# A change to a kernel

A Trainium2 kernel in raw Bass. Each change is traced through the code before it is run; then its result is given, and at the end why.

## The inputs

From the reference program:

~~~python
kernel_name = 'mk_vit_tower_d1_tok_img1024_r4_acc035'
~~~

The reference program's inputs, by name, type and shape:

~~~text
x: float32 [64, 3, 96, 96]
L0_tok_W1: float32 [768, 256]
L0_tok_b1: float32 [256]
L0_tok_W2: float32 [256, 256]
L0_tok_b2: float32 [256]
L0_attn_q_w: float32 [256, 256]
L0_attn_q_b: float32 [256]
L0_attn_k_w: float32 [256, 256]
L0_attn_k_b: float32 [256]
L0_attn_v_w: float32 [256, 256]
L0_attn_v_b: float32 [256]
L0_attn_o_w: float32 [256, 256]
L0_attn_o_b: float32 [256]
L0_ffn_task_ids: int32 [4]
L0_ffn_gw1: float32 [256, 512]
L0_ffn_gb1: float32 [512]
L0_ffn_gw2: float32 [512, 8]
L0_ffn_gb2: float32 [8]
L0_ffn_We1: float32 [8, 256, 512]
L0_ffn_be1: float32 [8, 512]
L0_ffn_We2: float32 [8, 512, 256]
L0_ffn_be2: float32 [8, 256]
L0_ffn_Ws1: float32 [256, 512]
L0_ffn_bs1: float32 [512]
L0_ffn_Ws2: float32 [512, 256]
L0_ffn_bs2: float32 [256]
~~~

## The kernel

This version passes the check below. Parts that the changes do not touch are left out, as marked.

~~~python
import concourse.bass as bass
from concourse import mybir
from contextlib import ExitStack
F32 = mybir.dt.float32
BF16 = mybir.dt.bfloat16
I32 = mybir.dt.int32
U32 = mybir.dt.uint32
ALU = mybir.AluOpType
ACT = mybir.ActivationFunctionType
AX = mybir.AxisListType
ds = bass.ds
P = 128
IMAGES, SEQ = 64, 36
D = 256
CD = D // P
KP = 768 // P
H, DH = 16, 16
HC = H // CD
HID = 512
CH = HID // P
E = 8
T = IMAGES * SEQ
NG = 3 * SEQ
GROUPS = -(-IMAGES // 3)
NL = T - (GROUPS - 1) * NG
ROW = D + 2
REGION = T + P
DUMMY = E * REGION
# ... lines 29 to 31 left out
C_ID = 0
C_MASK = C_ID + P
C_HEAD = C_MASK + NG
C_TRI = C_HEAD + HC
C_IOTA = C_TRI + P
C_BASE = C_IOTA + E
C_LT = C_BASE + E
# ... lines 39 to 45 stand in the diff
        self.g = turn * turns + r
        self.par = r % 2
        known = isinstance(self.g, int)
        self.exists = not known or 0 <= self.g < count
        self.n = NL if known and self.g == GROUPS - 1 else NG
    def use(self, slots):
        return self.turn * (self.turns // slots) + self.r // slots + 1
def wait(engine, semaphore, value):
    if isinstance(value, int) and value <= 0:
        return
    engine.wait_ge(semaphore, value)
def wait_alone(engine, semaphore, value):
    if isinstance(value, int) and value <= 0:
        return
    engine.wait_ge(semaphore, value)
    if not isinstance(value, int):
        engine.nop(nofuse=True)
def pipeline(engine, step, depth, count=GROUPS, turns=2):
    start = -(-(depth + 2) // turns) * turns
    stop = (count - 1) // turns * turns
    def run(turn, u):
        step(lambda s: Group(turns, turn + (u - s) // turns, (u - s) % turns, count))
    for t in range(start):
        run(t // turns, t % turns)
    with engine.Fori(start // turns, stop // turns) as turn:
        for u in range(turns):
            run(turn, u)
    for t in range(stop, count + depth):
        run(t // turns, t % turns)
def spread(ap, shape):
# ... lines 76 to 82 stand in the diff
        def sb(name, shape, dt=F32):
            return ctx.enter_context(nc.sbuf_tensor(name, shape, dt))
        def sem(name):
            return ctx.enter_context(nc.semaphore(name))
        const = sb("const", [P, C_N])
        ident = const[:, C_ID:C_ID + P]
        tri = const[:, C_TRI:C_TRI + P]
        ident_bf = sb("ident_bf", [P, NG], BF16)
        mask_bf = sb("mask_bf", [P, NG], BF16)
        ones = sb("ones", [P, P])
# ... lines 93 to 97 left out
        wo = sb("wo", [P, CD, D])
        gw1 = sb("gw1", [P, CD, HID])
# ... lines 100 to 111 stand in the diff
        xn2t_all = sb("xn2t_all", [P, CD, T])
        expo = sb("expo", [P, 1])
        arena = sb("arena", [P, E * CH * D + E * HID + E * D])
        we2 = arena[:, 0:E * CH * D]
        be1r = arena[:, E * CH * D:E * CH * D + E * HID]
        be2r = arena[:, E * CH * D + E * HID:]
# ... lines 118 to 130 left out
        def pair(*shape):
            return [piece(*shape), piece(*shape)]
        km = pair(CD * HC, NG)
        prob = piece(H, NG)
        prob_t = piece(H, NG)
# ... lines 136 to 141 stand in the diff
        tok = sb("tok", [P, D])
        stat = sb("stat", [P, 2, 6])
        mv = sb("mv", [P, 2, 2])
        rstd = sb("rstd", [P, 2, 1])
# ... lines 146 to 175 stand in the diff
        counts, ntile, start_t, end_t = (tf[:, i * E:(i + 1) * E] for i in range(4))
        wt = tf[:, 4 * E:5 * E]
# ... lines 178 to 190 left out
        xe = [late(ROW) for i in range(4)]
        xe_t = [late(CD, P) for i in range(2)]
        epre = late(HID)
        ehid = [late(HID) for i in range(2)]
# ... lines 195 to 214 stand in the diff
        @block.sync
        def _(sp):
            def load(dst, src, s, n=16):
                sp.dma_start(dst, src).then_inc(S[s], 16)
            load(w1, a["w1"], "w1_in")
            def load_patch(G):
                if not G.exists:
                    return
                wait(sp, S["emb_done"], G.g - 1)
# ... lines 224 to 227 left out
                dst = patch[G.par][:, :, 0:G.n]
                sp.dma_start(dst, src.rearrange("p (k n) -> p k n", k=KP)).then_inc(S[f"patch{G.par}_in"], 16)
            load_patch(Group(2, 0, 0, GROUPS))
# ... lines 231 to 237 stand in the diff
            load(wo[:], a["wo"], "wo_in")
# ... lines 239 to 245 left out
            load(gw2[:], a["gw2"], "gw2_in")
            load(ws1[:], a["ws1"], "ws1_in")
            load(ws2[:], a["ws2"], "ws2_in")
# ... lines 249 to 256 stand in the diff
            sp.wait_ge(S["tabled"], 1)
# ... lines 258 to 269 stand in the diff
            with sp.Fori(1, TILES // 4) as q:
# ... lines 271 to 274 left out
            sp.wait_ge(S["added"], 16 * TILES)
        @block.tensor
        def _(pe):
            mm = nc.tensor.matmul
# ... lines 279 to 301 left out
            def qkv(G):
                n = G.n
                pe.wait_ge(S["xnt_ready"], G.g + 1)
                wait(pe, S["k_ready"], G.g)
                wait(pe, S["xn2t_ready"], G.g - 1)
                for m in range(2 * CD):
                    for k in range(CD):
# ... lines 309 to 314 stand in the diff
            def scores(G):
# ... lines 316 to 318 left out
                for j in range(H // QUART):
                    wait(pe, S["probt_ready"], (G.g - 1) * 4 + j + 1)
# ... lines 321 to 325 left out
            def probs_t(G):
                n = G.n
                for j in range(H // QUART):
                    pe.wait_ge(S["exp_done"], G.g * 4 + j + 1)
# ... lines 330 to 333 left out
            def values(G):
                n = G.n
                pe.wait_ge(S["probt_ready"], G.g * 4 + 4)
# ... lines 337 to 355 stand in the diff
                for c in range(CD):
                    last = mm(bank[7][0:n, 0:D], att_t[:, c, 0:n], wo[:, c, :], start=c == 0, stop=c == CD - 1)
                last.then_inc(S["o_done"], 1)
# ... lines 359 to 364 stand in the diff
                last.then_inc(S["t3_done"], 1)
            def step_a(at):
# ... lines 367 to 374 stand in the diff
                    token(new)
                if old.exists:
# ... lines 377 to 381 left out
                if mid.exists:
# ... lines 383 to 388 stand in the diff
                pe.wait_ge(S[s], 16)
            pe.wait_ge(S["prep_dve"], 1)
            pipeline(pe, step_a, 2)
            def route_hidden(G):
                n = G.n
                wait(pe, S["gelu_done"], G.g - 1)
# ... lines 395 to 398 left out
                last.then_inc(S["gh_done"], 1)
# ... lines 400 to 416 stand in the diff
                    route_hidden(new)
# ... lines 418 to 434 stand in the diff
                for m in range(CH):
# ... lines 436 to 447 left out
            def step_c(at):
                if at(0).exists:
# ... lines 450 to 458 stand in the diff
            pe.wait_ge(S["late_in"], 48)
            pe.wait_ge(S["shgelu_done"], GROUPS)
            pe.wait_ge(S["acc_ready"], GROUPS)
            def expert_of(G):
                return pe.value_load(table[0:1, ds(G.g + TILES, 1)], min_val=0, max_val=E - 1)
            def rows_t(G):
                u4 = G.r
                wait(pe, S["xet_ready"], G.g - 1)
                pe.wait_ge(S[f"xe{u4}_in"], 16 * G.use(4))
# ... lines 468 to 471 left out
            def up(G):
# ... lines 473 to 478 left out
                last.then_inc(S["eh_done"], 1)
            def hidden_t(G):
                pe.wait_ge(S["egelu_done"], G.g + 1)
                wait(pe, S["eht_ready"], G.g - 1)
# ... lines 483 to 485 left out
                last.then_inc(S["eht_done"], 1)
# ... lines 487 to 493 stand in the diff
                last.then_inc(S["ey_done"], 1)
# ... lines 495 to 505 left out
        def _(act):
            def act_tanh(G):
                wait(act, S["silu_done"], G.g)
# ... lines 509 to 521 stand in the diff
                n = G.n
                act.wait_ge(S["pt_done"], G.g * 4 + j + 1)
                wait(act, S["pv_done"], G.g)
                nc.scalar.copy(prob_t[0:n, j * QUART:(j + 1) * QUART, 0:n], view(j, QUART, n)[0:n]).then_inc(
                    S["probt_ready"], 1)
            def act_xnt(G):
                act.wait_ge(S["t1_done"], G.g + 1)
                nc.scalar.copy(xn_t[:, :, 0:G.n], view(4, CD, G.n)).then_inc(S["xnt_ready"], 1)
# ... lines 530 to 532 left out
            def act_qk(G):
# ... lines 534 to 544 left out
                last.then_inc(S["k_ready"], 1)
            def step_a(at):
# ... lines 547 to 554 stand in the diff
                    act_exp(mid, 2)
# ... lines 556 to 560 left out
                if new.exists:
# ... lines 562 to 567 stand in the diff
            pipeline(act, step_a, 2)
            def act_gelu(G):
                n = G.n
                act.wait_ge(S["gh_done"], G.g + 1)
                wait(act, S["logit_done"], G.g - 1)
                for m in range(CH):
# ... lines 574 to 590 stand in the diff
                act.wait_ge(S["logit_done"], GROUPS)
# ... lines 592 to 596 left out
            def acc_store(G):
                act.wait_ge(S["acc_ready"], G.g + 1)
                act.dma_start(a["acc"][ds(G.g * NG, G.n), :], resid[0:G.n, ds(G.g * D, D)]).then_inc(S["acc_in"], 16)
            def step_c(at):
                if at(0).exists:
                    act_shared(at(0))
                if at(2).exists:
                    acc_store(at(2))
# ... lines 605 to 620 left out
        def _(dve):
            V = nc.vector
            dve.wait_ge(S["const_in"], 16)
            V.tensor_copy(ident_bf[:], const[:, C_ID:C_ID + NG])
# ... lines 625 to 632 stand in the diff
                dve.wait_ge(S["emb_done"], G.g + 1)
# ... lines 634 to 667 left out
            def dve_residual(G):
# ... lines 669 to 672 left out
                V.tensor_tensor(r, bank[7][0:n, 0:D], r, ALU.add).then_inc(S["x1_done"], 1)
                wait_alone(dve, S["x1_done"], G.g + 1)
                V.bn_stats(stat[0:n, 1, :], r).then_inc(S["ln2_stat"], 1)
                wait_alone(dve, S["ln2_stat"], G.g * 2 + 1)
                V.bn_aggr(mv[0:n, 1, :], stat[0:n, 1:2, :]).then_inc(S["ln2_stat"], 1)
            def dve_norm2(G):
                n = G.n
                dve.wait_ge(S["ln2_rstd"], G.g * 2 + 2)
                wait(dve, S["t3_done"], G.g)
# ... lines 682 to 700 stand in the diff
                if new.exists:
# ... lines 702 to 710 left out
                if new.exists:
                    dve_norm1(new)
# ... lines 713 to 791 stand in the diff
                done[0] += 1
                instruction.then_inc(st, 1)
                dve.wait_ge(st, done[0])
# ... lines 795 to 801 stand in the diff
            then(V.tensor_scalar(count_i[:, E:2 * E], count_i[:, E:2 * E], 7, None, ALU.logical_shift_right))
# ... lines 803 to 824 left out
            V.tensor_copy(table[:, :], table_f[:, 0:2 * TILES]).then_inc(S["tabled"], 1)
            def dve_shared(G):
                n = G.n
# ... lines 828 to 836 stand in the diff
                return dve.value_load(table[0:1, ds(G.g + TILES, 1)], min_val=0, max_val=E - 1)
            def dve_epre(G):
                e = expert_of(G)
                dve.wait_ge(S["eh_done"], G.g + 1)
                wait(dve, S["egelu_done"], G.g)
                V.tensor_tensor(epre[:, :], bank[2 + G.par][:, :], be1r[:, ds(e * HID, HID)], ALU.add).then_inc(
                    S["epre_done"], 1)
            def dve_eht(G):
# ... lines 845 to 862 stand in the diff
                    dve_ey(at(3))
                if at(2).exists:
                    dve_eht(at(2))
            dve.wait_ge(S["late_in"], 48)
            pipeline(dve, step_d, 3, TILES, 4)
        @block.gpsimd
# ... lines 869 to 876 stand in the diff
            G_.tensor_copy(pad[:, D:D + 1], const[:, C_PADT:C_PADT + 1]).then_inc(S["pad_set"], 1)
            pool.wait_ge(S["rows_in"], 16)
            def pool_rstd(G, i, stat_sem, steps, rstd_sem):
                n = G.n
                wait_alone(pool, S[stat_sem], (G.g + 1) * steps)
                G_.tensor_scalar(rstd[0:n, i, :], mv[0:n, i, 1:2], EPS, None, ALU.add).then_inc(S[rstd_sem], 1)
                pool.wait_ge(S[rstd_sem], G.g * 2 + 1)
                G_.tensor_tensor(rstd[0:n, i, :], rstd[0:n, i, :], expo[0:n, :], ALU.pow).then_inc(S[rstd_sem], 1)
# ... lines 885 to 892 left out
                G_.tensor_copy(routed[0:n, ds(G.g * D, D)], xn2[0:n, :]).then_inc(S["routed_ready"], 1)
                G_.tensor_tensor(r, r, bs2r[0:n, :], ALU.add).then_inc(S["pool_steps"], 1)
# ... lines 895 to 902 left out
            def step_a(at):
                new, old = at(0), at(2)
# ... lines 905 to 910 left out
                if new.exists:
# ... lines 912 to 942 stand in the diff
                    add_rows(at(3))
            pool.wait_ge(S["acc_in"], 16 * (GROUPS + 1))
            pipeline(pool, step_d, 3, TILES, 4)
            pool.wait_ge(S["added"], 16 * TILES)
def constants():
# ... lines 948 to 959 left out
    c[:, C_LT:C_LT + E * E] = (e[None] < e[:, None]).reshape(-1)
# ... lines 961 to 966 stand in the diff
    import concourse.bacc as bacc
    from concourse.bass_utils import run_bass_kernel_spmd
    x = {k.replace("L0_", ""): np.asarray(v) for k, v in inputs.items()}
    C, G, PS = 3, 6, 16
# ... lines 971 to 975 left out
    col = lambda v: v.reshape(-1, P).T
    arrays = {
# ... lines 978 to 990 left out
        "we2": x["ffn_We2"].reshape(E, CH, P, D).transpose(2, 0, 1, 3).reshape(P, -1),
# ... lines 992 to 999 stand in the diff
    a = {k[3:]: nc.dram_tensor(k, v.shape, F32, kind="ExternalInput").ap() for k, v in arrays.items()}
    a["slots"] = nc.dram_tensor("slots", [DUMMY + P, ROW], F32, kind="Internal").ap()
    a["acc"] = nc.dram_tensor("out_acc", [T + P, D], F32, kind="ExternalOutput").ap()
# ... lines 1003 to 1005 left out
~~~

## The check

Each version is built for the chip and then run in the instruction-level simulator with its race detector on. The run must end, and the outputs must be finite and agree with the reference within bounds. A version can fail by a data race, a semaphore race, a deadlock, NaN or inf, wrong values, a read of memory that it has not written, or a refusal by the build. The simulator fills memory that was never written with NaN and refuses most reads of bytes that still belong to an earlier tile. The race detector takes semaphore waits and drains, with what follows from them, as order. Queue order serves between TensorE's matmuls and transposes, except in the row-tile case below; on another engine it does not order a compute instruction's write after an earlier compute instruction's read, whatever the distance. It also counts as data races, when nothing orders them, two engines on one PSUM bank and 32-partition quadrant, reads included; two matmuls from different row tiles of one tiling mode into one bank and quadrant; and two Pool instructions in which different Q7 cores both read or both write the same 16 partitions, the cores being counted from each operand's start partition. A wait on an engine's compute instruction covers its earlier compute instructions. Most reads of SBUF or PSUM bytes last written under another tensor's name are refused, padding included.

## Change 1, to the kernel above

~~~diff
--- before.py
+++ after.py
@@ -39,7 +39,11 @@
 C_J = C_LT + E * E
 C_TOK = C_J + TILES * E
 C_PADT = C_TOK + GROUPS
-C_N = C_PADT + 1
+C_VALID = C_PADT + 1
+C_N = C_VALID + 1
+CHOOSE = 4
+ROUTE = 17
+VGAP = P - DH
 class Group:
     def __init__(self, turns, turn, r, count):
         self.turns, self.turn, self.r = turns, turn, r
@@ -76,7 +80,6 @@
     return ap.unsqueeze(1).broadcast_to(shape)
 def spread_in(ap, shape):
     return ap.unsqueeze(2).broadcast_to(shape)
-ROUTE, SLOT = 15, 4
 def vit_kernel(nc, a):
     ctx = ExitStack()
     with ctx:
@@ -100,12 +103,12 @@
         gw2 = sb("gw2", [P, CH, E])
         ws1 = sb("ws1", [P, CD, HID])
         ws2 = sb("ws2", [P, CH, D])
-        cols = sb("cols", [P, CD + 2 * CD + 2 * CH])
+        cols = sb("cols", [P, CD + 2 * CD + 2 * CH + 1])
         b1c, qkbc = cols[:, 0:CD], cols[:, CD:3 * CD]
-        gb1c, bs1c = cols[:, 3 * CD:3 * CD + CH], cols[:, 3 * CD + CH:]
-        rows = sb("rows", [P, 4 * D + E])
+        gb1c, bs1c = cols[:, 3 * CD:3 * CD + CH], cols[:, 3 * CD + CH:3 * CD + 2 * CH]
+        gb2c = cols[0:E, 3 * CD + 2 * CH:]
+        rows = sb("rows", [P, 4 * D])
         b2r, vbr, obr, bs2r = (rows[:, i * D:(i + 1) * D] for i in range(4))
-        gb2r = rows[:, 4 * D:]
         we1 = sb("we1", [P, E * CD * HID])
         resid = sb("resid", [P, GROUPS * D])
         routed = sb("routed", [P, GROUPS * D])
@@ -136,6 +139,7 @@
         diff = pair(QUART, NG)
         patch = pair(KP, NG)
         q_t = pair(CD, NG)
+        v_wide = pair(VGAP + H * P)
         pre = sb("pre", [P, CD, NG])
         tanh_h = sb("tanh_h", [P, CD, NG])
         silu = sb("silu", [P, CD, NG])
@@ -146,30 +150,36 @@
         xn = sb("xn", [P, D])
         xn_t = sb("xn_t", [P, CD, NG])
         k_t = sb("k_t", [P, CD, NG])
-        v_ext = [sb(f"v_ext{i}", [P, H, DH + 1]) for i in range(2)]
         smax = sb("smax", [P, QUART])
-        rsum = sb("rsum", [P, H, 1])
-        att = sb("att", [P, D])
+        rsum = sb("rsum", [P, H])
+        rsum_w = sb("rsum_w", [P, H, DH])
+        rsum_t = sb("rsum_t", [P, CD, NG])
         att_t = sb("att_t", [P, CD, NG])
         xn2 = sb("xn2", [P, D])
         gh = [wqk[:, i, 0:CH * NG].rearrange("p (c n) -> p c n", c=CH) for i in range(2)]
-        logit = sb("logit", [P, E])
-        top = sb("top", [P, E])
-        topi = sb("topi", [P, E], U32)
-        topf = sb("topf", [P, 2])
-        hot = [sb(f"hot{i}", [P, 2, E]) for i in range(2)]
-        chosen = [sb(f"chosen{i}", [P, E]) for i in range(2)]
-        before = [sb(f"before{i}", [P, E]) for i in range(2)]
-        slot_of = sb("slot_of", [P, E])
-        slot_tmp = sb("slot_tmp", [P, 2, E])
-        slot_f = sb("slot_f", [P, 2])
+        logit_t = [sb(f"logit_t{i}", [E, NG]) for i in range(2)]
+        at_ = [E * CH * D]
+        def batch(*shape):
+            n = GROUPS
+            for d in shape:
+                n *= d
+            v = arena[:, at_[0]:at_[0] + n]
+            at_[0] += n
+            if len(shape) == 1:
+                return v.rearrange("p (g e) -> p g e", g=GROUPS)
+            return v.rearrange("p (g k e) -> p g k e", g=GROUPS, k=shape[0])
+        logit, order = sb("logit", [P, E]), sb("order", [P, E])
+        whose = sb("whose", [P, E], U32)
+        top, chosen = batch(E), batch(E)
+        before = [batch(E) for i in range(2)]
+        place_of, num, den = batch(E), batch(E), batch(E)
+        topf, hot, hot_place = batch(2), batch(2, E), batch(2, E)
+        gsum = batch(1)
+        assert at_[0] <= E * CH * D + E * HID
+        slot_f = sb("slot_f", [P, GROUPS * 2])
+        gates = sb("gates", [P, GROUPS, 2])
+        count_all = sb("count_all", [P, E])
         slot_i = [sb(f"slot_i{i}", [P, 2], U32) for i in range(2)]
-        gap = sb("gap", [P, E])
-        half_tanh = sb("half_tanh", [P, E])
-        num = sb("num", [P, E])
-        den = sb("den", [P, E])
-        gsum = sb("gsum", [P, 1])
-        gates = [sb(f"gates{i}", [P, 2]) for i in range(2)]
         sent = [[sb(f"sent{k}{i}", [P, ROW]) for i in range(2)] for k in range(2)]
         pad = sb("pad", [P, ROW])
         tf = tokw[0:1, 0:8 * E + 5 * TILES * E]
@@ -195,20 +205,22 @@
         ehid_t = [late(CH, P) for i in range(2)]
         ey = late(D)
         eout = [late(D) for i in range(2)]
-        etok = [sb(f"etok{i}", [P, 1], U32) for i in range(2)]
+        etok = [sb(f"etok{i}", [P, 1], U32) for i in range(4)]
+        egate = [sb(f"egate{i}", [P, 1]) for i in range(4)]
         bank = [ctx.enter_context(nc.psum_tensor(f"bank{i}", [P, 512], F32)) for i in range(8)]
         def view(b, c, n):
             return bank[b][:, 0:c * NG].rearrange("p (c n) -> p c n", n=NG)[:, :, 0:n]
         S = {name: sem(name) for name in """
             const_in w1_in w2_in wqk_in wv_in wo_in cols_in rows_in gw1_in gw2_in ws1_in ws2_in we1_in late_in
-            patch0_in patch1_in prep_dve prep_steps before_set pool_steps
+            patch0_in patch1_in prep_dve prep_steps v_zeroed pool_steps
             emb_done pre_done tanh_done silu_done tok_done ln1_stat ln1_rstd ln1_done base_done t1_done xnt_ready
             qk_done v_done q_ready k_ready km_ready v_ready score_done smax_done diff_done exp_done pt_done
-            probt_ready pv_done rsum_done att_done t2_done attt_ready o_done x1_done ln2_stat ln2_rstd ln2_done
+            probt_ready pv_done rsum_done rt_done rt_ready attt_ready o_done x1_done ln2_stat ln2_rstd ln2_done
             t3_done xn2t_ready routed_ready
-            gh_done gelu_done logit_done route htanh_done rank_done scatter0 scatter1 slot_steps sent_ready totals_done table_steps tabled pad_set pads_in padacc_in
+            gh_done gelu_done logit_done logit_out logitt_done choose route htanh_done rank_done
+            scatter0 scatter1 sent_steps sent_ready totals_done table_steps tabled pad_set pads_in padacc_in
             sh_done shgelu_done so_done acc_ready acc_in
-            xe0_in xe1_in xe2_in xe3_in xet_done xet_ready eh_done epre_done egelu_done eht_done eht_ready
+            xe0_in xe1_in xe2_in xe3_in xet_done xet_ready meta_done eh_done epre_done egelu_done eht_done eht_ready
             ey_done eyb_done eout_ready ey_steps added out_done
         """.split()}
         block = ctx.enter_context(nc.Block())
@@ -231,7 +243,7 @@
             load(cols[:], a["cols"], "cols_in")
             load(const[:], a["const"], "const_in")
             load(w2, a["w2"], "w2_in")
-            load(rows[:], a["rows"].broadcast_to([P, 4 * D + E]), "rows_in")
+            load(rows[:], a["rows"].broadcast_to([P, 4 * D]), "rows_in")
             load_patch(Group(2, 0, 1, GROUPS))
             load(wqk[:], a["wqk"], "wqk_in")
             load(wv[:], a["wv"], "wv_in")
@@ -249,8 +261,6 @@
             load(we1[:], a["we1"], "we1_in")
             sp.wait_ge(S["pv_done"], GROUPS)
             load(we2, a["we2"], "late_in")
-            load(be1r, a["be1"].broadcast_to([P, E * HID]), "late_in")
-            load(be2r, a["be2"].broadcast_to([P, E * D]), "late_in")
             sp.wait_ge(S["pad_set"], 1)
             sp.dma_start(a["slots"][DUMMY:DUMMY + P, :], pad[:]).then_inc(S["pads_in"], 16)
             sp.dma_start(a["acc"][T:T + P, :], pad[:, 0:D]).then_inc(S["acc_in"], 16)
@@ -258,12 +268,17 @@
             for e in range(E):
                 c = sp.value_load(count_i[0:1, e:e + 1], min_val=0, max_val=T)
                 sp.dma_start(a["slots"][ds(c + e * REGION, P), :], pad[:]).then_inc(S["pads_in"], 16)
+            sp.wait_ge(S["tabled"], 1)
+            sp.wait_ge(S["sent_ready"], 1)
+            load(be1r, a["be1"].broadcast_to([P, E * HID]), "late_in")
+            load(be2r, a["be2"].broadcast_to([P, E * D]), "late_in")
             sp.wait_ge(S["pads_in"], 16 * (E + 1))
             sp.wait_ge(S["scatter0"], 16 * 2 * (GROUPS // 2))
             sp.wait_ge(S["scatter1"], 16 * 2 * (GROUPS // 2))
             def tile_load(j, u):
                 r = sp.value_load(table[0:1, ds(j, 1)], min_val=0, max_val=DUMMY)
-                wait(sp, S["added"], (j - 3) * 16)
+                wait(sp, S["xet_done"], j - 3)
+                wait(sp, S["meta_done"], j - 3)
                 sp.dma_start(xe[u], a["slots"][ds(r, P), :]).then_inc(S[f"xe{u}_in"], 16)
             for j in range(4):
                 tile_load(j, j)
@@ -309,6 +324,7 @@
                         last = mm(bank[6][:, m * NG:m * NG + n], wqk[:, k, m * P:(m + 1) * P], xn_t[:, k, 0:n],
                                   start=k == 0, stop=k == CD - 1)
                 last.then_inc(S["qk_done"], 1)
+                wait(pe, S["rt_ready"], G.g)
                 for k in range(CD):
                     last = mm(bank[5][0:n, 0:D], xn_t[:, k, 0:n], wv[:, k, :], start=k == 0, stop=k == CD - 1)
                 last.then_inc(S["v_done"], 1)
@@ -337,19 +353,21 @@
                 pe.wait_ge(S["v_ready"], G.g + 1)
                 wait(pe, S["x1_done"], G.g)
                 for h in range(H):
-                    last = mm(bank[7][0:n, h * (DH + 1):(h + 1) * (DH + 1)], prob_t[0:n, h, 0:n],
-                              v_ext[G.par][0:n, h, :], start=True, stop=True)
+                    at = VGAP + h * P - DH * (h % HC)
+                    c = h // HC
+                    last = mm(bank[7][:, c * NG:c * NG + n], v_wide[G.par][0:n, at:at + P], prob_t[0:n, h, 0:n],
+                              start=h % HC == 0, stop=h % HC == HC - 1)
                 last.then_inc(S["pv_done"], 1)
-            def att_trans(G):
-                n = G.n
-                pe.wait_ge(S["att_done"], G.g + 1)
-                wait(pe, S["xn2t_ready"], G.g)
+            def sums_t(G):
+                n = G.n
+                pe.wait_ge(S["rsum_done"], G.g * 3 + 3)
                 nxt = min(G.g + 2, GROUPS) if isinstance(G.g, int) else G.g + 2
-                pe.wait_ge(S["k_ready"], nxt)
+                pe.wait_ge(S["ln1_done"], nxt)
                 for c in range(CD):
-                    last = nc.tensor.transpose(bank[6][:, c * NG:c * NG + n], att[0:n, c * P:(c + 1) * P],
+                    last = nc.tensor.transpose(bank[5][:, c * NG:c * NG + n],
+                                               rsum_w[0:n, c * HC:(c + 1) * HC, :].rearrange("p h d -> p (h d)"),
                                                ident[0:n, 0:n])
-                last.then_inc(S["t2_done"], 1)
+                last.then_inc(S["rt_done"], 1)
             def project(G):
                 n = G.n
                 pe.wait_ge(S["attt_ready"], G.g + 1)
@@ -359,6 +377,9 @@
             def norm2_t(G):
                 n = G.n
                 pe.wait_ge(S["ln2_done"], G.g + 1)
+                nxt = min(G.g + 2, GROUPS) if isinstance(G.g, int) else G.g + 2
+                pe.wait_ge(S["k_ready"], nxt)
+                wait(pe, S["xn2t_ready"], G.g)
                 for c in range(CD):
                     last = nc.tensor.transpose(bank[6][:, c * NG:c * NG + n], xn2[0:n, c * P:(c + 1) * P],
                                                ident[0:n, 0:n])
@@ -367,8 +388,6 @@
                 new, mid, old = at(0), at(1), at(2)
                 if new.exists:
                     embed(new)
-                if old.exists:
-                    att_trans(old)
                 if mid.exists:
                     scores(mid)
                 if new.exists:
@@ -383,6 +402,8 @@
                     values(mid)
                 if old.exists:
                     norm2_t(old)
+                if mid.exists:
+                    sums_t(mid)
                 if new.exists:
                     qkv(new)
             for s in "w1_in const_in w2_in wqk_in wv_in wo_in".split():
@@ -400,17 +421,17 @@
             def route_logits(G):
                 n = G.n
                 pe.wait_ge(S["gelu_done"], G.g + 1)
-                wait(pe, S["route"], (G.g - 1) * ROUTE + 1)
+                wait(pe, S["logit_out"], G.g - 1)
                 for c in range(CH):
-                    last = mm(bank[2][0:n, 0:E], gh[G.par][:, c, 0:n], gw2[:, c, :], start=c == 0, stop=c == CH - 1)
+                    last = mm(bank[2 + G.par][0:E, 0:n], gw2[:, c, :], gh[G.par][:, c, 0:n], start=c == 0,
+                              stop=c == CH - 1)
                 last.then_inc(S["logit_done"], 1)
-            def route_rank(G):
-                n = G.n
-                pe.wait_ge(S["route"], G.g * ROUTE + 7)
-                wait(pe, S["slot_steps"], (G.g - 1) * SLOT + 1)
-                mm(bank[3][0:n, 0:E], tri[0:n, 0:n], chosen[G.par][0:n, :], start=True, stop=False)
-                mm(bank[3][0:n, 0:E], ones[:, 0:n], before[G.par][:, :], start=False, stop=True).then_inc(
-                    S["rank_done"], 1)
+            def logits_t(G):
+                n = G.n
+                wait(pe, S["choose"], (G.g - 2) * CHOOSE + 1)
+                wait_alone(pe, S["logit_out"], G.g + 1)
+                nc.tensor.transpose(bank[4 + G.par][0:n, 0:E], logit_t[G.par][:, 0:n], ident[0:E, 0:E]).then_inc(
+                    S["logitt_done"], 1)
             def step_b(at):
                 new, mid, old = at(0), at(1), at(2)
                 if new.exists:
@@ -418,17 +439,20 @@
                 if mid.exists:
                     route_logits(mid)
                 if old.exists:
-                    route_rank(old)
+                    logits_t(old)
             pe.wait_ge(S["gw1_in"], 16)
             pe.wait_ge(S["gw2_in"], 16)
-            pe.wait_ge(S["before_set"], 1)
             pe.wait_ge(S["xn2t_ready"], GROUPS)
             pe.wait_ge(S["probt_ready"], 4 * GROUPS)
             pipeline(pe, step_b, 2)
-            pe.wait_ge(S["slot_steps"], (GROUPS - 1) * SLOT + 1)
-            pe.wait_ge(S["route"], GROUPS * ROUTE)
-            mm(bank[3][0:1, 0:E], ones[:, 0:1], before[GROUPS % 2][:, :], start=True, stop=True).then_inc(
-                S["totals_done"], 1)
+            def rank():
+                pe.wait_ge(S["route"], 11)
+                ranks = bank[6][0:NG, 0:GROUPS * E]
+                mm(ranks, tri[0:NG, 0:NG], chosen[0:NG].rearrange("p g e -> p (g e)"), start=True, stop=False)
+                mm(ranks, ones[0:NG, 0:NG], before[1][0:NG].rearrange("p g e -> p (g e)"), start=False,
+                   stop=True).then_inc(S["rank_done"], 1)
+                mm(bank[7][0:1, 0:E], ones[0:NG, 0:1], count_all[0:NG, :], start=True, stop=True).then_inc(
+                    S["totals_done"], 1)
             def shared_hidden(G):
                 n = G.n
                 wait(pe, S["shgelu_done"], G.g - 1)
@@ -450,9 +474,12 @@
                     shared_hidden(at(0))
                 if at(1).exists:
                     shared_out(at(1))
+                if isinstance(at(0).g, int) and at(0).g == 2:
+                    rank()
             pe.wait_ge(S["ws1_in"], 16)
             pe.wait_ge(S["ws2_in"], 16)
             pe.wait_ge(S["gelu_done"], GROUPS)
+            pe.wait_ge(S["choose"], CHOOSE * GROUPS)
             pipeline(pe, step_c, 1)
             pe.wait_ge(S["tabled"], 1)
             pe.wait_ge(S["we1_in"], 16)
@@ -487,7 +514,7 @@
             def down(G):
                 e = expert_of(G)
                 pe.wait_ge(S["eht_ready"], G.g + 1)
-                wait(pe, S["ey_steps"], (G.g - 2) * 3 + 1)
+                wait(pe, S["ey_steps"], (G.g - 2) * 2 + 1)
                 for c in range(CH):
                     last = mm(bank[6 + G.par][:, 0:D], ehid_t[G.par][:, c, :], we2[:, ds(e * (CH * D) + c * D, D)],
                               start=c == 0, stop=c == CH - 1)
@@ -509,13 +536,14 @@
                 act.wait_ge(S["pre_done"], G.g + 1)
                 nc.scalar.activation(tanh_h[:, :, 0:G.n], pre[:, :, 0:G.n], ACT.Tanh, scale=0.5).then_inc(
                     S["tanh_done"], 1)
-            def act_attt(G):
-                act.wait_ge(S["t2_done"], G.g + 1)
-                nc.scalar.copy(att_t[:, :, 0:G.n], view(6, CD, G.n)).then_inc(S["attt_ready"], 1)
+            def act_rt(G):
+                act.wait_ge(S["rt_done"], G.g + 1)
+                nc.scalar.copy(rsum_t[:, :, 0:G.n], view(5, CD, G.n)).then_inc(S["rt_ready"], 1)
             def act_exp(G, j):
                 n = G.n
                 act.wait_ge(S["diff_done"], G.g * 4 + j + 1)
                 wait(act, S["pt_done"], (G.g - 1) * 4 + j + 1)
+                wait(act, S["rsum_done"], (G.g - 1) * 3 + 1)
                 nc.scalar.activation(prob[0:n, j * QUART:(j + 1) * QUART, 0:n], diff[j % 2][0:n, :, 0:n], ACT.Exp,
                                      scale=DH ** -0.5).then_inc(S["exp_done"], 1)
             def act_probt(G, j):
@@ -547,8 +575,6 @@
                 new, mid, old = at(0), at(1), at(2)
                 if new.exists:
                     act_tanh(new)
-                if old.exists:
-                    act_attt(old)
                 if mid.exists:
                     act_exp(mid, 0)
                     act_exp(mid, 1)
@@ -562,6 +588,8 @@
                     act_xnt(new)
                 if old.exists:
                     act_xn2t(old)
+                if mid.exists:
+                    act_rt(mid)
                 if new.exists:
                     act_qk(new)
             act.wait_ge(S["cols_in"], 16)
@@ -574,17 +602,12 @@
                     last = nc.scalar.activation(gh[G.par][:, m, 0:n], bank[G.par][:, m * NG:m * NG + n], ACT.Gelu,
                                                 bias=gb1c[:, m:m + 1])
                 last.then_inc(S["gelu_done"], 1)
-            def act_half_tanh(G):
-                n = G.n
-                act.wait_ge(S["route"], G.g * ROUTE + 9)
-                nc.scalar.activation(half_tanh[0:n, :], gap[0:n, :], ACT.Tanh, scale=0.5).then_inc(
-                    S["htanh_done"], 1)
             def step_b(at):
                 if at(0).exists:
                     act_gelu(at(0))
-                if at(1).exists:
-                    act_half_tanh(at(1))
             pipeline(act, step_b, 2)
+            act.wait_ge(S["route"], 10)
+            nc.scalar.activation(num[0:NG], num[0:NG], ACT.Tanh, scale=0.5).then_inc(S["htanh_done"], 1)
             def act_shared(G):
                 n = G.n
                 act.wait_ge(S["sh_done"], G.g + 1)
@@ -625,8 +648,6 @@
             V.tensor_copy(mask_bf[:], const[:, C_MASK:C_MASK + NG])
             dve.wait_ge(S["w2_in"], 16)
             V.tensor_scalar(w2, w2, 0.5, None, ALU.mult)
-            V.memset(v_ext[0][:, :, DH:DH + 1], 1.0)
-            V.memset(v_ext[1][:, :, DH:DH + 1], 1.0)
             V.memset(ones[:], 1.0).then_inc(S["prep_dve"], 1)
             def dve_silu(G):
                 n = G.n
@@ -682,19 +703,28 @@
                 wait(dve, S["routed_ready"], G.g)
                 V.tensor_scalar(xn2[0:n, :], resid[0:n, ds(G.g * D, D)], mv[0:n, 1, 0:1], rstd[0:n, 1, :],
                                 ALU.subtract, ALU.mult).then_inc(S["ln2_done"], 1)
+            def dve_sums(G):
+                n = G.n
+                r = S["rsum_done"]
+                dve.wait_ge(S["exp_done"], G.g * 4 + 4)
+                V.reduce_sum(rsum[0:n, :], prob[0:n, :, 0:n], AX.X).then_inc(r, 1)
+                dve.wait_ge(r, G.g * 3 + 1)
+                V.reciprocal(rsum[0:n, :], rsum[0:n, :]).then_inc(r, 1)
+                dve.wait_ge(r, G.g * 3 + 2)
+                wait(dve, S["rt_done"], G.g)
+                V.tensor_copy(rsum_w[0:n, :, :], spread_in(rsum[0:n, :], [n, H, DH])).then_inc(r, 1)
             def dve_attention(G):
                 n = G.n
                 dve.wait_ge(S["pv_done"], G.g + 1)
-                o = bank[7][0:n, 0:H * (DH + 1)].rearrange("p (h d) -> p h d", d=DH + 1)
-                V.reciprocal(rsum[0:n, :, :], o[:, :, DH:DH + 1]).then_inc(S["rsum_done"], 1)
-                dve.wait_ge(S["rsum_done"], G.g + 1)
-                wait(dve, S["t2_done"], G.g)
-                V.tensor_tensor(att[0:n, :].rearrange("p (h d) -> p h d", d=DH), o[:, :, 0:DH],
-                                rsum[0:n, :, :].broadcast_to([n, H, DH]), ALU.mult).then_inc(S["att_done"], 1)
+                dve.wait_ge(S["rt_ready"], G.g + 1)
+                wait(dve, S["o_done"], G.g)
+                V.tensor_tensor(att_t[:, :, 0:n], view(7, CD, n), rsum_t[:, :, 0:n], ALU.mult).then_inc(
+                    S["attt_ready"], 1)
             def dve_values(G):
                 n = G.n
                 dve.wait_ge(S["v_done"], G.g + 1)
-                V.tensor_tensor(v_ext[G.par][0:n, :, 0:DH], bank[5][0:n, 0:D].rearrange("p (h d) -> p h d", d=DH),
+                dst = v_wide[G.par][0:n, VGAP:].rearrange("p (h d) -> p h d", d=P)[:, :, 0:DH]
+                V.tensor_tensor(dst, bank[5][0:n, 0:D].rearrange("p (h d) -> p h d", d=DH),
                                 vbr[0:n, :].rearrange("p (h d) -> p h d", d=DH), ALU.add).then_inc(S["v_ready"], 1)
             def step_a(at):
                 new, mid, old = at(0), at(1), at(2)
@@ -713,79 +743,84 @@
                 if old.exists:
                     dve_residual(old)
                 if mid.exists:
-                    dve_attention(mid)
+                    dve_sums(mid)
                 if old.exists:
                     dve_norm2(old)
+                if mid.exists:
+                    dve_attention(mid)
                 if new.exists:
                     dve_values(new)
             dve.wait_ge(S["cols_in"], 16)
             dve.wait_ge(S["rows_in"], 16)
+            dve.wait_ge(S["v_zeroed"], 1)
             pipeline(dve, step_a, 2)
+            def dve_logits(G):
+                wait(dve, S["logitt_done"], G.g - 1)
+                dve.wait_ge(S["logit_done"], G.g + 1)
+                V.tensor_scalar(logit_t[G.par][:, 0:G.n], bank[2 + G.par][0:E, 0:G.n], gb2c, None, ALU.add).then_inc(
+                    S["logit_out"], 1)
             def choose(G):
                 n = G.n
-                r, base = S["route"], G.g * ROUTE
-                dve.wait_ge(S["logit_done"], G.g + 1)
-                V.tensor_tensor(logit[0:n, :], bank[2][0:n, 0:E], gb2r[0:n, :], ALU.add).then_inc(r, 1)
-                wait_alone(dve, r, base + 1)
-                V.max(top[0:n, :], logit[0:n, :]).then_inc(r, 1)
-                wait_alone(dve, r, base + 2)
-                V.max_index(topi[0:n, :], top[0:n, :], logit[0:n, :]).then_inc(r, 1)
-                dve.wait_ge(r, base + 3)
-                V.tensor_copy(topf[0:n, :], topi[0:n, 0:2]).then_inc(r, 1)
-                dve.wait_ge(r, base + 4)
-                for k in range(2):
-                    V.tensor_scalar(hot[G.par][0:n, k, :], const[0:n, C_IOTA:C_IOTA + E], topf[0:n, k:k + 1], None,
-                                    ALU.is_equal).then_inc(r, 1)
-                dve.wait_ge(r, base + 6)
-                wait(dve, S["rank_done"], G.g - 1)
-                V.tensor_tensor(chosen[G.par][0:n, :], hot[G.par][0:n, 0, :], hot[G.par][0:n, 1, :],
-                                ALU.add).then_inc(r, 1)
-                dve.wait_ge(r, base + 7)
-                wait(dve, S["rank_done"], G.g)
-                nxt, cur = before[(G.r + 1) % 2], before[G.par]
-                if n < NG:
-                    V.tensor_copy(nxt[:, :], cur[:, :]).then_inc(S["before_set"], 1)
-                    dve.wait_ge(S["before_set"], 2)
-                V.tensor_tensor(nxt[0:n, :], cur[0:n, :], chosen[G.par][0:n, :], ALU.add).then_inc(r, 1)
-                V.tensor_scalar(gap[0:n, :], top[0:n, :], top[0:n, 0:1], None, ALU.subtract).then_inc(r, 1)
-            def gate(G):
-                n = G.n
-                r, base = S["route"], G.g * ROUTE
-                dve.wait_ge(S["htanh_done"], G.g + 1)
-                V.tensor_scalar(num[0:n, :], half_tanh[0:n, :], 1.0, None, ALU.add).then_inc(r, 1)
-                V.tensor_scalar(den[0:n, :], half_tanh[0:n, :], -1.0, 1.0, ALU.mult, ALU.add).then_inc(r, 1)
-                dve.wait_ge(r, base + 11)
-                V.reciprocal(den[0:n, :], den[0:n, :]).then_inc(r, 1)
-                dve.wait_ge(r, base + 12)
-                V.scalar_tensor_tensor(out=num[0:n, :], in0=num[0:n, :], scalar=1.0, in1=den[0:n, :], op0=ALU.mult,
-                                       op1=ALU.mult, accum_out=gsum[0:n, :]).then_inc(r, 1)
-                dve.wait_ge(r, base + 13)
-                V.reciprocal(gsum[0:n, :], gsum[0:n, :]).then_inc(r, 1)
-                dve.wait_ge(r, base + 14)
-                wait(dve, S["sent_ready"], G.g - 1)
-                V.tensor_scalar(gates[G.par][0:n, :], num[0:n, 0:2], gsum[0:n, :], None, ALU.mult).then_inc(r, 1)
-            def slots(G):
-                n = G.n
-                r, base = S["slot_steps"], G.g * SLOT
-                dve.wait_ge(S["rank_done"], G.g + 1)
-                V.tensor_tensor(slot_of[0:n, :], bank[3][0:n, 0:E], const[0:n, C_BASE:C_BASE + E],
-                                ALU.add).then_inc(r, 1)
-                dve.wait_ge(r, base + 1)
-                V.tensor_tensor(slot_tmp[0:n, :, :], hot[G.par][0:n, :, :], spread(slot_of[0:n, :], [n, 2, E]),
-                                ALU.mult).then_inc(r, 1)
-                dve.wait_ge(r, base + 2)
-                V.reduce_sum(slot_f[0:n, :], slot_tmp[0:n, :, :], AX.X).then_inc(r, 1)
-                dve.wait_ge(r, base + 3)
-                wait(dve, S[f"scatter{G.par}"], (G.use(2) - 1) * 32)
-                V.tensor_copy(slot_i[G.par][0:n, :], slot_f[0:n, :]).then_inc(r, 1)
+                r = S["choose"]
+                dve.wait_ge(S["logitt_done"], G.g + 1)
+                V.tensor_copy(logit[0:n, :], bank[4 + G.par][0:n, 0:E]).then_inc(r, 1)
+                wait_alone(dve, r, G.g * CHOOSE + 1)
+                V.max(order[0:n, :], logit[0:n, :]).then_inc(r, 1)
+                wait_alone(dve, r, G.g * CHOOSE + 2)
+                V.max_index(whose[0:n, :], order[0:n, :], logit[0:n, :]).then_inc(r, 1)
+                V.tensor_copy(of_group(top, E, G), order[0:n, :])
+                dve.wait_ge(r, G.g * CHOOSE + 3)
+                V.tensor_copy(of_group(topf, 2, G), whose[0:n, 0:2]).then_inc(r, 1)
+            def of_group(x, width, G):
+                return x[0:G.n].rearrange("p g e -> p (g e)")[:, ds(G.g * width, width)]
             def step_b(at):
                 if at(1).exists:
-                    choose(at(1))
+                    dve_logits(at(1))
                 if at(2).exists:
-                    slots(at(2))
-                if at(1).exists:
-                    gate(at(1))
+                    choose(at(2))
+            dve.wait_ge(S["pv_done"], GROUPS)
+            V.memset(top[:, GROUPS - 1, :], 0.0)
+            V.memset(topf[:, GROUPS - 1, :], 0.0).then_inc(S["prep_dve"], 1)
+            dve.wait_ge(S["prep_dve"], 2)
             pipeline(dve, step_b, 2)
+            rt = S["route"]
+            nth = [0]
+            def after(instruction):
+                nth[0] += 1
+                instruction.then_inc(rt, 1)
+                dve.wait_ge(rt, nth[0])
+            dve.wait_ge(S["choose"], CHOOSE * GROUPS)
+            a2 = lambda x: x[0:NG]
+            four = [NG, GROUPS, 2, E]
+            iota4 = const[0:NG, C_IOTA:C_IOTA + E].unsqueeze(1).unsqueeze(1).broadcast_to(four)
+            after(V.tensor_tensor(a2(hot), iota4, a2(topf).unsqueeze(3).broadcast_to(four), ALU.is_equal))
+            after(V.tensor_tensor(a2(chosen), a2(hot)[:, :, 0, :], a2(hot)[:, :, 1, :], ALU.add))
+            after(V.tensor_scalar(a2(chosen)[:, GROUPS - 1, :], a2(chosen)[:, GROUPS - 1, :],
+                                  const[0:NG, C_VALID:C_VALID + 1], None, ALU.mult))
+            V.memset(before[0][:, 0:1, :], 0.0)
+            after(V.tensor_copy(a2(before[0])[:, 1:, :], a2(chosen)[:, 0:GROUPS - 1, :]))
+            for i in range(5):
+                old, new, by = a2(before[i % 2]), a2(before[(i + 1) % 2]), 1 << i
+                V.tensor_copy(new[:, 0:by, :], old[:, 0:by, :])
+                after(V.tensor_tensor(new[:, by:, :], old[:, by:, :], old[:, 0:GROUPS - by, :], ALU.add))
+            after(V.tensor_tensor(a2(num), a2(top), a2(top)[:, :, 0:1].broadcast_to([NG, GROUPS, E]), ALU.subtract))
+            after(V.tensor_tensor(count_all[0:NG, :], a2(before[1])[:, GROUPS - 1, :], a2(chosen)[:, GROUPS - 1, :],
+                                  ALU.add))
+            dve.wait_ge(S["htanh_done"], 1)
+            after(V.tensor_scalar(a2(den), a2(num), -1.0, 1.0, ALU.mult, ALU.add))
+            after(V.reciprocal(a2(den), a2(den)))
+            after(V.scalar_tensor_tensor(out=a2(num).rearrange("p g e -> p (g e)"),
+                                         in0=a2(num).rearrange("p g e -> p (g e)"), scalar=1.0,
+                                         in1=a2(den).rearrange("p g e -> p (g e)"), op0=ALU.add, op1=ALU.mult))
+            after(V.reduce_sum(a2(gsum).rearrange("p g e -> p (g e)"), a2(num), AX.X))
+            after(V.reciprocal(a2(gsum), a2(gsum)))
+            after(V.tensor_tensor(gates[0:NG], a2(num)[:, :, 0:2], a2(gsum).broadcast_to([NG, GROUPS, 2]), ALU.mult))
+            assert nth[0] == ROUTE, nth[0]
+            dve.wait_ge(S["rank_done"], 1)
+            after(V.tensor_tensor(a2(place_of), bank[6][0:NG, 0:GROUPS * E].rearrange("p (g e) -> p g e", e=E),
+                                  spread(const[0:NG, C_BASE:C_BASE + E], [NG, GROUPS, E]), ALU.add))
+            after(V.tensor_tensor(a2(hot_place), a2(hot), a2(place_of).unsqueeze(2).broadcast_to(four), ALU.mult))
+            after(V.reduce_sum(slot_f[0:NG, :], a2(hot_place).rearrange("p g k e -> p (g k) e"), AX.X))
             st = S["table_steps"]
             done = [0]
             def then(instruction):
@@ -795,7 +830,7 @@
             def by_expert(x):
                 return spread(x, [1, TILES, E])
             dve.wait_ge(S["totals_done"], 1)
-            then(V.tensor_copy(counts, bank[3][0:1, 0:E]))
+            then(V.tensor_copy(counts, bank[7][0:1, 0:E]))
             then(V.tensor_copy(count_i[:, 0:E], counts))
             then(V.tensor_scalar(wt, counts, float(P - 1), None, ALU.add))
             then(V.tensor_copy(count_i[:, E:2 * E], wt))
@@ -828,9 +863,23 @@
                 r = resid[0:n, ds(G.g * D, D)]
                 dve.wait_ge(S["so_done"], G.g + 1)
                 V.tensor_tensor(r, bank[4 + G.par][0:n, 0:D], r, ALU.add).then_inc(S["acc_ready"], 1)
+            def build(G):
+                n = G.n
+                st = S["sent_steps"]
+                wait(dve, S[f"scatter{G.par}"], (G.use(2) - 1) * 32)
+                for k in range(2):
+                    out = sent[k][G.par]
+                    V.tensor_copy(out[0:n, 0:D], routed[0:n, ds(G.g * D, D)])
+                    V.tensor_copy(out[0:n, D:D + 1], const[0:n, ds(G.g + C_TOK, 1)])
+                    V.tensor_copy(out[0:n, D + 1:D + 2],
+                                  gates[0:n].rearrange("p g k -> p (g k)")[:, ds(G.g * 2 + k, 1)])
+                V.tensor_copy(slot_i[G.par][0:n, :], slot_f[0:n, ds(G.g * 2, 2)]).then_inc(S["sent_ready"], 1)
             def step_c(at):
+                if at(0).exists:
+                    build(at(0))
                 if at(1).exists:
                     dve_shared(at(1))
+            dve.wait_ge(S["routed_ready"], GROUPS)
             dve.wait_ge(S["pool_steps"], GROUPS)
             pipeline(dve, step_c, 1)
             def expert_of(G):
@@ -845,18 +894,24 @@
                 dve.wait_ge(S["eht_done"], G.g + 1)
                 V.tensor_copy(ehid_t[G.par][:, :, :],
                               bank[4 + G.par][:, :].rearrange("p (c n) -> p c n", c=CH)).then_inc(S["eht_ready"], 1)
+            def dve_meta(G):
+                dve.wait_ge(S[f"xe{G.r}_in"], 16 * G.use(4))
+                wait(dve, S["added"], (G.g - 3) * 16)
+                V.tensor_copy(etok[G.r][:, :], xe[G.r][:, D:D + 1])
+                V.tensor_copy(egate[G.r][:, :], xe[G.r][:, D + 1:D + 2]).then_inc(S["meta_done"], 1)
             def dve_ey(G):
                 e = expert_of(G)
-                x = xe[G.r]
                 dve.wait_ge(S["ey_done"], G.g + 1)
+                dve.wait_ge(S["meta_done"], G.g + 1)
                 V.tensor_tensor(ey[:, :], bank[6 + G.par][:, 0:D], be2r[:, ds(e * D, D)], ALU.add).then_inc(
                     S["ey_steps"], 1)
                 wait(dve, S["added"], (G.g - 1) * 16)
-                V.tensor_copy(etok[G.par][:, :], x[:, D:D + 1]).then_inc(S["ey_steps"], 1)
-                dve.wait_ge(S["ey_steps"], G.g * 3 + 1)
-                V.tensor_scalar(eout[G.par][:, :], ey[:, :], x[:, D + 1:D + 2], None, ALU.mult).then_inc(
+                dve.wait_ge(S["ey_steps"], G.g * 2 + 1)
+                V.tensor_scalar(eout[G.par][:, :], ey[:, :], egate[G.r][:, :], None, ALU.mult).then_inc(
                     S["ey_steps"], 1)
             def step_d(at):
+                if at(0).exists:
+                    dve_meta(at(0))
                 if at(1).exists:
                     dve_epre(at(1))
                 if at(3).exists:
@@ -869,8 +924,8 @@
         def _(pool):
             G_ = nc.gpsimd
             G_.memset(expo[:], -0.5)
-            G_.memset(before[0][:], 0.0)
-            G_.memset(before[1][:], 0.0).then_inc(S["before_set"], 1)
+            G_.memset(v_wide[0], 0.0)
+            G_.memset(v_wide[1], 0.0).then_inc(S["v_zeroed"], 1)
             G_.memset(pad[:], 0.0).then_inc(S["prep_steps"], 1)
             pool.wait_ge(S["const_in"], 16)
             pool.wait_ge(S["prep_steps"], 1)
@@ -912,31 +967,21 @@
                     pool_keys(new)
             pipeline(pool, step_a, 2)
             def send(G):
-                n, u = G.n, G.use(2)
-                wait_alone(pool, S[f"scatter{G.par}"], (u - 1) * 32)
-                for k in range(2):
-                    G_.tensor_copy(sent[k][G.par][0:n, 0:D], routed[0:n, ds(G.g * D, D)])
-                    G_.tensor_copy(sent[k][G.par][0:n, D:D + 1], const[0:n, ds(G.g + C_TOK, 1)])
-                wait_alone(pool, S["route"], (G.g + 1) * ROUTE)
-                for k in range(2):
-                    last = G_.tensor_copy(sent[k][G.par][0:n, D + 1:D + 2], gates[G.par][0:n, k:k + 1])
-                last.then_inc(S["sent_ready"], 1)
-                pool.wait_ge(S["sent_ready"], G.g + 1)
-                wait_alone(pool, S["slot_steps"], (G.g + 1) * SLOT)
+                n = G.n
+                wait_alone(pool, S["sent_ready"], G.g + 1)
                 for k in range(2):
                     G_.indirect_dma_start(
                         out=a["slots"], out_offset=bass.IndirectOffsetOnAxis(ap=slot_i[G.par][0:n, k:k + 1], axis=0),
                         in_=sent[k][G.par][0:n, :], in_offset=None).then_inc(S[f"scatter{G.par}"], 16)
-            def step_b(at):
-                if at(2).exists:
-                    send(at(2))
-            pool.wait_ge(S["routed_ready"], GROUPS)
-            pipeline(pool, step_b, 2)
+            def step_c(at):
+                if at(0).exists:
+                    send(at(0))
+            pipeline(pool, step_c, 1)
             def add_rows(G):
-                pool.wait_ge(S["ey_steps"], (G.g + 1) * 3)
+                pool.wait_ge(S["ey_steps"], (G.g + 1) * 2)
                 wait_alone(pool, S["added"], G.g * 16)
                 G_.indirect_dma_start(
-                    out=a["acc"], out_offset=bass.IndirectOffsetOnAxis(ap=etok[G.par][:, 0:1], axis=0),
+                    out=a["acc"], out_offset=bass.IndirectOffsetOnAxis(ap=etok[G.r][:, 0:1], axis=0),
                     in_=eout[G.par][:, :], in_offset=None, compute_op=ALU.add).then_inc(S["added"], 16)
             def step_d(at):
                 if at(3).exists:
@@ -961,6 +1006,7 @@
     c[:, C_J:C_J + TILES * E] = np.repeat(np.arange(TILES), E)
     c[:, C_TOK:C_TOK + GROUPS] = np.arange(GROUPS)[None] * NG + q[:, None]
     c[:, C_PADT] = T + q
+    c[:, C_VALID] = q < NL
     return c
 def kernel(**inputs):
     import numpy as np
@@ -992,8 +1038,8 @@
         "be1": x["ffn_be1"].reshape(1, -1),
         "be2": x["ffn_be2"].reshape(1, -1),
         "cols": np.concatenate([col(x["tok_b1"]), col(x["attn_q_b"]), col(x["attn_k_b"]), col(x["ffn_gb1"]),
-                                col(x["ffn_bs1"])], axis=1),
-        "rows": np.concatenate([x["tok_b2"], x["attn_v_b"], x["attn_o_b"], x["ffn_bs2"], x["ffn_gb2"]])[None],
+                                col(x["ffn_bs1"]), np.pad(x["ffn_gb2"], (0, P - E))[:, None]], axis=1),
+        "rows": np.concatenate([x["tok_b2"], x["attn_v_b"], x["attn_o_b"], x["ffn_bs2"]])[None],
     }
     arrays = {f"in_{k}": np.ascontiguousarray(v) for k, v in arrays.items()}
     nc = bacc.Bacc("TRN2", target_bir_lowering=False, num_devices=1)
~~~

### Trace

1. The hunks in order.
   - Constants: `C_VALID`, CHOOSE=4, ROUTE=17, VGAP=112.
   - Buffers: `cols` gains gb2c, `v_wide` joins the pieces, route tensors become `batch` views of `arena`, and `rsum_w`, `rsum_t`, `gates`, `etok`, `egate` are reshaped.
   - SP: be1/be2 loads move after `tabled` and `sent_ready`; tile loads wait on `xet_done` and `meta_done`.
   - PE: `values` writes bank 7 transposed, `sums_t` uses bank 5, logits use banks 2 to 5, `rank` uses banks 6 and 7.
   - ACT: `act_rt`, a new wait in `act_exp`, one batched tanh.
   - DVE: `dve_sums`, new attention, `dve_logits`, `choose`, batched route, `build`, `dve_meta`.
   - Pool: `v_wide` memsets and a shorter `send`.
   - Host: `cols`, `rows`, `C_VALID`.

2. Sizes: GROUPS=22, NG=108, NL=36. The batches start at 8192 and take 176 (top), 176 (chosen), 352 (before), 528 (place_of, num, den), 44, 352, 352 and 22. That is 2002 floats, ending at 10194, under 12288. The assertion holds.

3. Do the head windows in `values` mix heads? `at = VGAP + h*P - DH*(h % HC)`. For h=0, at=112, and the next head at 240 is excluded by the window end 240. For h=7, at=112+896-112=896; head 6 occupies 880 to 895, so it is excluded, and head 7 at 1008 lands in column 112. For h=15, at=1920 and the end is 2048, inside 2160. The gaps are zeroed by Pool, and DVE waits on `v_zeroed`. The second `start` at h=8 clears bits over the bank, but the first half is finished and its data stays, as the Trainium skill's PSUM page states. The placement is right.

4. Bank 5 in `sums_t(g)`: it waits `ln1_done` ≥ g+2, and `act_rt` reads before `rt_ready`. `wait(pe, S["rt_ready"], G.g)` in `qkv(g+1)` then needs g+1, so the v matmul follows the ACT read. Bank 7 is read by DVE before `attt_ready`, which `project` awaits, and the next `values` awaits `x1_done`. Bank 6 in `norm2_t(g)` waits `k_ready` ≥ g+2, an earlier step's work, and `xn2t_ready` ≥ g. No cycle appears among these.

5. `choose` increments: copy, max, max_index and topf copy make 4, equal to CHOOSE. `order` is copied into `top` without an increment. Can the next `V.max` overtake that read? It follows a wait on the next group's copy, and that wait covers earlier DVE instructions. Closed. `logit_t` is rewritten after `logitt_done` ≥ g-1, and bank 4+par after the group g-2 copy.

6. Route count: hot 1, chosen 2, valid 3, shift 4, scans 5 to 9, num 10, count_all 11, den 12, reciprocal 13, product 14, sum 15, reciprocal 16, gates 17. ACT waits 10 and PE waits 11, both correct. Scan steps 1, 2, 4, 8, 16 cover 22 groups; i=4 writes `before[1]`, the operand PE uses. For the last group, rows 36 to 107 have topf=0 from the memset, giving chosen=2, and `C_VALID` multiplies them to 0. The gates are (1+t)/(1-t) over their sum, finite since t ≤ 0.

7. Does `rank` at g=2 deadlock? The prologue runs t=0 to 3, so it issues once, at t=2. `shared_hidden(2)` needs `shgelu_done` ≥ 1 and no DVE shared work. `shared_out(1)` writes bank 5; its waits are left out. ACT can proceed to groups 0 and 1 after the tanh. DVE waits on `rank_done` before `dve_shared(0)`. No printed line closes a cycle.

8. `build(2)` waits scatter0 ≥ 32, meaning both scatters of group 0; its `sent_ready` increment covers the earlier copies. Tile loads: j=4 waits `xet_done` ≥ 1 and `meta_done` ≥ 1, tile 0's two readers. `dve_meta(4)` waits `added` ≥ 16, so etok slot 0 is free. `ey_steps` is 2 per tile everywhere. These close.

9. Moved read: `prob` had PE's transposes as its reader. Now DVE also has `V.reduce_sum(rsum[0:n, :], prob[0:n, :, 0:n], AX.X)`. Who overwrites `prob`? ACT's next exp does, guarded by `wait(act, S["rsum_done"], (G.g - 1) * 3 + 1)`: for g=5 this is 13, the reduce of group 4. Closed within the pipeline.

10. Who else overwrites those bytes? `pv_done` ≥ 22 guards the SP line `load(we2, a["we2"], "late_in")`, and we2 is arena[0:8192]. The body of `piece` is left out, but the new DVE wait on `pv_done` before writing `top`, and SP's same wait before arena loads, show stage A pieces living in arena. In printed order km takes 3456, prob 1728, prob_t 1728, diff 864, patch 1296, q_t 432 and v_wide 4320, total 13824 of 14336. With at most 512 unseen floats ahead, prob lies between 3456 and 5696, inside we2.

11. Does `pv_done` = 22 imply that the reduce of group 21 is done? `values(21)` waits `probt_ready` 88, `v_ready` 22 and `x1_done` ≥ 21. The first follows exp and PE transposes, not the reduce. `v_ready` 22 is `dve_values(21)`, issued in the step where 21 is new, before `dve_sums(21)`. `x1_done` 21 is `dve_residual(20)`, issued just before `dve_sums(21)` in the same DVE step. None contains `rsum_done` 64. `sums_t(21)` waits for that, but PE issues it after `values(21)`, whose last matmul already incremented `pv_done`.

12. Could another wait on SP help? `load_patch(21)` waits `emb_done` 20, far earlier. The exp guard ends with `act_exp(21)` at `rsum_done` 61, the group 20 reduce. The printed run is `we1` load, `pv_done` wait, `we2` load, with nothing between. So SP may write we2 over prob rows 0 to 35 while DVE reads them. The Trainium skill's DMA page gives only semaphore waits as order for a DMA.

13. be1r and be2r, by contrast, come after `tabled` and `sent_ready`, hence after `rank_done`, `htanh_done` and every batch read. That move closes.

14. The counts, windows and banks close. What remains is the DVE read of `prob` for group 21 against the `we2` DMA, with no ordering on any path. The exact base of `prob` is unseen, but the sizes leave little room elsewhere. The forecast is a data race reported there first; finite wrong sums would be only a consequence of it.

Verdict before the run: it fails with a data race (chance of passing: 14 in 100).

### Result

The version failed with a data race.

~~~text
RaceCondition: Single-core race (core 0)
WRITE(arena) without proper synchronization with prior op READ(arena) which is DVE instruction #524, but this WRITE is only synchronized with DVE instructions through #521. The current op is SDMA packets on HWDGE queue of SP (qSPDynamicHW) engines 0,1,2,3,4,5,6,7,8,9,10,11,12,13,14,15 (#35 on engine 0).
Prior Instruction I-4177 : DVE TensorReduce wait:S[exp_done]>=88 out=[dt.float32@rsum_set:[[16, 36], [1, 16]]] in=[dt.float32@arena_set+3456:[[14336, 36], [108, 16], [1, 36]]] op=AluOpType.add axis=AxisListType.X  update:S[rsum_done]++1
Current Instruction I-101 :  SP DMACopy wait:S[pv_done]>=22 out=[dt.float32@arena_set:[[14336, 128], [1, 8192]]] in=[dt.float32@in_we2_set:[[8192, 128], [1, 8192]]] queue=qSPDynamicHW mode=Copy oob_is_err=True cce_op=AluOpType.bypass single_packet=False ant_dge_precooked=True  update:S[late_in]+=16
~~~

## Trying a fix

Step 11 found this. I-4177, wait `exp_done` 88, is group 21's `reduce_sum`, reading `prob` at arena column 3456; I-101 is SP's `we2` load over columns 0 to 8191, held only by `pv_done` 22. SP must also wait for DVE's last `rsum_done` increment, 66.

~~~diff
--- before.py
+++ after.py
@@ -261,4 +261,5 @@
             load(we1[:], a["we1"], "we1_in")
             sp.wait_ge(S["pv_done"], GROUPS)
+            sp.wait_ge(S["rsum_done"], GROUPS * 3)
             load(we2, a["we2"], "late_in")
             sp.wait_ge(S["pad_set"], 1)
~~~

Each `dve_sums` raises `rsum_done` by three, so 22 groups end at exactly 66 and the wait can be met; its steps need nothing that SP loads later. The reduce of group 21 then precedes the load. DVE's own writes to `top` already follow the reduce through its waits. The batched routing, the late `be1r` and `be2r` loads and the new tile waits close on paper, but the left-out bodies of `late` and `shared_out` could still hide a second fault. Chance of passing: 80 in 100.

The patched version passed the check.

The run confirms the wait cures the fault; the patched version was not run on a chip. "SP must also wait for DVE's last `rsum_done` increment, 66" overstates it: 64 covers the reduce, and the later increments are ordered after it, so `(GROUPS - 1) * 3 + 1` would do. At 66, the `we2` load also waits for the last reciprocal and `rsum_w` copy, which touch none of its bytes. No run tested the other hunks alone.

## Why change 1 failed

In the passing kernel the row sums came from the ones column of `v_ext`. The reader of `prob` was TensorE, by the wait on `exp_done` in `probs_t` (its transpose lines are left out), and `values` follows those transposes through `probt_ready`, so `pv_done` covered them.

The deciding rule, that a DMA write must be ordered after an engine's read by semaphore waits or drains, with what follows from them, is the check's; the message shows that this order is missing for these two instructions. By the Trainium skill's DMA page the wait is taken on the issuing sequencer, so nothing holds this write for DVE on a chip either.

The trace in hindsight. The forecast was right, and for the real cause. Steps 9 to 12 decided it, and they hold. One detail of step 1 is false and decides nothing: `rsum_w`, `rsum_t` and `egate` are new buffers, not reshaped ones. Step 10 rested on the left-out body of `piece` and inferred that stage A pieces live in `arena`, with `prob` "between 3456 and 5696"; the message puts it at the low end, with no floats ahead of `km`. Step 7 left the waits of `shared_out` open; the patched version passed with one SP wait added, so in the simulator they close no deadlock. That pass also agrees with the counts and banks of steps 2 to 8 there, but says nothing of the chip.

To carry over. When a change gives an engine a new read of a buffer whose bytes a later write reuses, by a DMA or by an engine, follow the last group's read to the semaphore that releases that write; a guard on the next group's overwrite does not cover the last group.
